# A change to a kernel

A Trainium2 kernel in raw Bass. Each change is traced through the code before it is run; then its result is given, and at the end why.

## The inputs

The reference program's inputs, by name, type and shape:

~~~text
x: float32 [6250, 256]
src: int32 [106250]
dst: int32 [106250]
edge_type_16: int32 [106250]
edge_weight1: float32 [106250, 1]
L0_gnn_weight: float32 [16, 256, 256]
L0_gnn_gate_weight: float32 [16, 256, 1]
L0_ffn_router_w: float32 [8, 256]
L0_ffn_w1: float32 [8, 256, 256]
L0_ffn_b1: float32 [8, 256]
L0_ffn_w2: float32 [8, 256, 256]
L0_ffn_b2: float32 [8, 256]
~~~

## The kernel

This version passes the check below. Parts that the changes do not touch are left out, as marked.

~~~python
import concourse.bass as bass
from concourse import mybir
from contextlib import ExitStack
FP32 = mybir.dt.float32
I32 = mybir.dt.int32
ALU = mybir.AluOpType
ACT = mybir.ActivationFunctionType
AX = mybir.AxisListType
N, E, R, F = 6250, 106250, 16, 256
P = 128
KH = F // P
EXP = 8
TILES = -(-N // P)
LAST_ROWS = N - (TILES - 1) * P
BATCH = 2 * P
BATCHES = -(-N // BATCH)
NPAD = BATCHES * BATCH
GROUP = 4 * P
GPI = 8
GROUPS = -(-E // GROUP)
ROUNDS = GROUPS // GPI
FULL = E // GROUP
REST = E - FULL * GROUP
WIN = 128
AGGW = NPAD + WIN
THIRD = (8, 16)
SLOTS = 4
EPS = 1e-5
RSQRT_MAGIC = float(0x5F3759DF)
assert GROUPS == ROUNDS * GPI and P < FULL < 2 * P
class Chain:
    def __init__(self, engine, sem, base=0):
        self.engine, self.sem, self.base, self.n = engine, sem, base, 0
    def __call__(self, instruction):
        instruction.then_inc(self.sem, 1)
        self.n += 1
        self.engine.wait_ge(self.sem, self.base + self.n)
def build(nc, x, src, dst, etype, eweight, gw, ggate, router, w1, b1, w2, b2, out):
    assert GPI * 4 * F == R * F * 2
    table = nc.dram_tensor("message_table", (N * R, F), FP32, kind="Internal").ap()
    group_dram = nc.dram_tensor("group_numbers", (2 * P, 2), FP32, kind="Internal").ap()
    ctx = ExitStack()
    with ctx:
        def sb(name, shape, dt=FP32):
            return ctx.enter_context(nc.sbuf_tensor(name, shape, dt))
        def sem(name):
            return ctx.enter_context(nc.semaphore(name))
        res = sb("res", [P, 2 * BATCHES, F])
# ... lines 49 to 54 left out
        w1s = sb("w1s", [P, EXP, KH, F])
        w2s = sb("w2s", [P, EXP, KH, F])
        b2s = sb("b2s", [EXP, F])
# ... lines 58 to 77 left out
        S = sb("S", [P, SLOTS, 4, WIN])
        red = sb("red", [P, 2])
        span = sb("span", [P, 2, 2])
        acc = sb("acc", [P, 2, F])
        grow = acc[0:1, :, :].rearrange("o u f -> o (u f)").rearrange("o (g k) -> o g k", k=2)
        scan = sb("scan", [1, 2, 64])
        half = sb("half", [1, 2, GPI // 2 * ROUNDS])
        low_tab = sb("low_tab", [1, GROUPS], I32)
        extra_tab = sb("extra_tab", [1, ROUNDS], I32)
        ready_tab = sb("ready_tab", [1, 64], I32)
        aggS = hT[:, :, :, :].rearrange("p u h q -> p (u h q)").rearrange("p (h n) -> p h n", h=KH)
        tokS = hn
        xT = sb("xT", [P, KH, BATCH])
        hid = sb("hid", [P, 2, KH, BATCH])
        lg = sb("lg", [P, 2, EXP])
        pr = sb("pr", [P, 2, EXP])
        comb = sb("comb", [P, 2, EXP])
        cmp = sb("cmp", [P, 2, EXP, EXP])
        cmp2 = sb("cmp2", [P, 2, EXP, EXP])
        lower = sb("lower", [P, EXP, EXP])
        col = sb("col", [P, 2])
        combT = sb("combT", [EXP, 2, P])
        bank = [ctx.enter_context(nc.psum_tensor(f"bank{n}", [P, 512], FP32)) for n in range(8)]
        x_in = [sem(f"x_in{n}") for n in range(5)]
        small_in, b2_in, raw_in, grow_in = sem("small_in"), sem("b2_in"), sem("raw_in"), sem("grow_in")
# ... lines 103 to 123 left out
        relu_ok, agg_tr, tok_chain, tok_ok, tok_tr, xT_ok = (
            sem("relu_ok"), sem("agg_tr"), sem("tok_chain"), sem("tok_ok"), sem("tok_tr"), sem("xT_ok"))
        logit_mm, exp_ready, exp_ok, route_chain = (
            sem("logit_mm"), sem("exp_ready"), sem("exp_ok"), sem("route_chain"))
        comb_ok = sem("comb_ok")
        comb_tr, combT_ok, bias_mm, acc_init = sem("comb_tr"), sem("combT_ok"), sem("bias_mm"), sem("acc_init")
        h_mm, hid_ok, y_mm, y_added = sem("h_mm"), sem("hid_ok"), sem("y_mm"), sem("y_added")
        out_done, acc_free = sem("out_done"), sem("acc_free")
        hold = sem("hold")
        block = ctx.enter_context(nc.Block())
        @block.sync
        def _(sp):
            def load_x(n, t0, t1):
                sp.dma_start(res[:, t0:t1, :], x[t0 * P:t1 * P, :].rearrange("(t p) f -> p t f", p=P)
                             ).then_inc(x_in[n], 16)
# ... lines 139 to 162 left out
            sp.wait_ge(res_zero, 1)
            sp.dma_start(res[0:LAST_ROWS, TILES - 1, :], x[(TILES - 1) * P:N, :]).then_inc(x_in[4], 16)
            sp.dma_start(b2s[:, :], b2).then_inc(b2_in, 16)
            def write_half(slot, q2, node, count, rows_n=P):
                sp.wait_ge(evac_act, count)
                sp.wait_ge(evac_dve, count)
                span_ = R * F // 2
                dstv = table[bass.ds(node * R, rows_n * R), :].rearrange("(n r) f -> n (r f)", r=R)
                sp.dma_start(dstv[:, q2 * span_:(q2 + 1) * span_], rows[0:rows_n, slot, q2 * span_:(q2 + 1) * span_]
                             ).then_inc(table_out[slot], 16)
            def write_tiles(i0, i1):
                with sp.Fori(i0, i1) as i:
                    write_half(0, 0, i * (2 * P), i * 8 + 4)
                    write_half(0, 1, i * (2 * P), i * 8 + 6)
                    write_half(1, 0, i * (2 * P) + P, i * 8 + 8)
                    sp.wait_ge(table_out[0], i * 32 + 32)
                    sp.sem_inc(rows_free, 1)
                    write_half(1, 1, i * (2 * P) + P, i * 8 + 10)
                    sp.wait_ge(table_out[1], i * 32 + 32)
                    sp.sem_inc(rows_free, 1)
# ... lines 183 to 190 left out
            write_half(0, 1, (TILES - 1) * P, (TILES - 1) * 4 + 6, LAST_ROWS)
            sent = sp.alloc_register("sent")
            sp.reg_mov(sent, 0)
            sp.sem_inc(acc_free, 1)
            sp.wait_ge(tabs_ok, 1)
            with sp.Fori(0, ROUNDS) as i:
                lo = sp.value_load(ready_tab[0:1, bass.ds(i, 1)], min_val=0, max_val=BATCHES)
                hi = sp.value_load(ready_tab[0:1, bass.ds(i + 1, 1)], min_val=0, max_val=BATCHES)
                first = sp.snap((lo < 1) * 1 + lo, min_val=0, max_val=BATCHES)
                with sp.If(first < hi):
                    with sp.Fori(first, hi):
                        b = sp.snap(sent, min_val=0, max_val=BATCHES - 2)
                        sp.wait_ge(y_added, b * (2 * EXP) + (2 * EXP + 2))
                        sp.dma_start(out[bass.ds(b * BATCH, BATCH), :].rearrange("(u p) f -> p u f", p=P),
                                     acc[:, :, :]).then_inc(out_done, 16)
                        sp.wait_ge(out_done, b * 16 + 16)
                        sp.sem_inc(acc_free, 1)
                        sp.reg_add(sent, sent, 1)
            sp.wait_ge(y_added, BATCHES * 2 * EXP + 2)
            left = N - (BATCHES - 1) * BATCH
            for u in range(2):
                n0 = (BATCHES - 1) * BATCH + u * P
                n1 = min(n0 + P, N)
                if n1 > n0:
                    sp.dma_start(out[n0:n1, :], acc[0:n1 - n0, u, :]).then_inc(out_done, 16)
            sp.wait_ge(out_done, 16 * (BATCHES - 1) + 16 * (-(-left // P)))
        @block.gpsimd
        def _(pool):
            chain = Chain(pool, pool_chain)
            chain(pool.memset(small[:, :], 0.0))
            pool.sem_inc(small_zero, 1)
            chain(pool.memset(ident[:, :], 0.0))
            pool.affine_select(out=ident[:, :], in_=ident[:, :], compare_op=ALU.not_equal, fill=1.0, base=0,
                               pattern=[[-1, P]], channel_multiplier=1).then_inc(ident_ok, 1)
            pool.memset(raw[:, 0, 1, :].bitcast(I32), 0)
            pool.memset(raw[:, 1, 1, :].bitcast(I32), NPAD - 1)
            pool.memset(raw[:, 2, 1, :].bitcast(I32), 0)
            pool.memset(raw[:, 3, 1, :], 0.0).then_inc(raw_zero, 1)
            pool.iota(iotai[:, :], pattern=[[1, WIN]], base=0, channel_multiplier=0).then_inc(iota_ok, 1)
            pool.wait_ge(iota_ok, 1)
            pool.tensor_copy(iota[:, :], iotai[:, :]).then_inc(iota_ok, 1)
            chain(pool.memset(lower[:, :, :], 1.0))
            chain(pool.affine_select(out=lower[:, :, :], in_=lower[:, :, :], compare_op=ALU.is_gt, fill=0.0, base=0,
                                     pattern=[[1, EXP], [-1, EXP]], channel_multiplier=0))
            pool.wait_ge(span_ok, 1)
            chain(pool.tensor_copy(raw[:, 1, :, :], raw[:, 1, :, :].bitcast(I32)))
            for b in range(2):
                chain(pool.tensor_scalar(raw[:, 1, b, :], raw[:, 1, b, :], span[:, b, 0:1], None, ALU.subtract))
            chain(pool.tensor_scalar(raw[:, 0, :, :], raw[:, 0, :, :].bitcast(I32), float(R), None, ALU.mult))
            chain(pool.tensor_copy(raw[:, 2, :, :], raw[:, 2, :, :].bitcast(I32)))
            pool.tensor_tensor(raw[:, 0, :, :], raw[:, 0, :, :], raw[:, 2, :, :], ALU.add
                               ).then_inc(edges_ok, 1)
            pool.dma_start(group_dram.rearrange("(b q) k -> q b k", q=P), span[:, :, :]).then_inc(span_out, 16)
            pool.wait_ge(span_out, 16)
            pool.dma_start(grow[:, :, :], group_dram.rearrange("(o g) k -> o g k", o=1)).then_inc(grow_in, 16)
            pool.wait_ge(edge_ev[0], 3)
            pool.wait_ge(edge_ev[1], 3)
            pool.wait_ge(table_out[0], 32 * (TILES // 2 + 1))
            pool.wait_ge(table_out[1], 32 * (TILES // 2))
            pool.sem_inc(hold, 1)
            passes = pool.alloc_register("passes")
            pool.reg_mov(passes, 0)
            with pool.Fori(0, ROUNDS // 2) as i:
                for h in range(2):
                    extra = pool.value_load(extra_tab[0:1, bass.ds(i * 2 + h, 1)], min_val=0, max_val=NPAD // WIN)
                    p = pool.snap(passes, min_val=0, max_val=1 << 20)
                    pool.wait_ge(seg_mm, p * GPI + 1)
                    pool.sem_inc(hold, 1)
                    pool.tensor_copy(idx[:, h, :], keyT[:, bass.ds(i * (2 * GPI) + h * GPI, GPI), :].rearrange("p g j -> p (g j)")
                                     ).then_inc(idx_ok, 1)
                    pool.wait_ge(idx_ok, i * 2 + (h + 1))
                    for r in range(GPI):
                        pool.wait_ge(seg_mm, p * GPI + (r + 1))
                        pool.sem_inc(turn_free, 1)
                        for j in range(4):
                            pool.indirect_dma_start(
                                out=ring[:, r * 4 + j, :], out_offset=None, in_=table[:, :],
                                in_offset=bass.IndirectOffsetOnAxis(ap=idx[:, h, r * 4 + j:r * 4 + j + 1], axis=0),
                            ).then_inc(gathered[r], 16)
                    pool.reg_add(passes, passes, extra + 1)
        @block.scalar
        def _(act):
# ... lines 273 to 278 left out
            def copy_hT(u, t):
                act.wait_ge(tr_done, t + 3)
                act.wait_ge(mm_done, t * 8 + 8)
                act.activation(hT[:, u, :, :], bank[4 + u][:, 0:KH * P].rearrange("p (h q) -> p h q", h=KH), ACT.Copy
                               ).then_inc(hT_ok, 1)
            def gates_and_rows(u, t):
                act.wait_ge(gate_mm, t + 1)
                act.wait_ge(rows_free, t + 1)
                act.activation(gate[:, u, :], bank[6][:, 0:R], ACT.Sigmoid).then_inc(gate_ok, 1)
                act.wait_ge(gate_ok, t + 2)
                for k in range(4):
# ... lines 290 to 297 left out
            def part1(i0, i1):
                with act.Fori(i0, i1) as i:
                    copy_hT(1, i * 2 + 1)
                    gates_and_rows(0, i * 2)
                    copy_hT(0, i * 2 + 2)
                    gates_and_rows(1, i * 2 + 1)
            part1(0, THIRD[1])
            for n, dst_ in ((0, keyT), (2, relT), (4, wT)):
                act.wait_ge(edge_tr, n + 1)
                act.activation(dst_[:, 0:P, :].rearrange("p g j -> p j g"),
                               bank[7][:, :].rearrange("p (j g) -> p j g", j=4), ACT.Copy).then_inc(edge_ev[0], 1)
            part1(THIRD[1], TILES // 2)
            gates_and_rows(0, TILES - 1)
            act.sem_inc(hid_ok, 2)
            act.wait_ge(tabs_ok, 1)
            done = act.alloc_register("batches")
            act.reg_mov(done, 0)
            mixed = act.alloc_register("mixed")
            act.reg_mov(mixed, 0)
            def experts(b):
                for e in range(EXP):
                    act.wait_ge(h_mm, b * EXP + (e + 1))
                    act.wait_ge(y_mm, b * EXP + (e + 1))
                    for h in range(KH):
                        ins = act.activation(hid[:, e % 2, h, :], bank[2 + e % 2][:, h * BATCH:(h + 1) * BATCH],
                                             ACT.Gelu, bias=smallT[:, 0, 64 + e * KH + h:65 + e * KH + h])
                    ins.then_inc(hid_ok, 1)
            with act.Fori(0, ROUNDS) as i:
                lo = act.value_load(ready_tab[0:1, bass.ds(i, 1)], min_val=0, max_val=BATCHES)
                hi = act.value_load(ready_tab[0:1, bass.ds(i + 1, 1)], min_val=0, max_val=BATCHES)
                with act.If(lo < hi):
                    with act.Fori(lo, hi):
                        f = act.snap(done, min_val=0, max_val=BATCHES - 1)
                        with act.If(f > 0):
# ... lines 332 to 334 left out
                        act.activation(xT[:, :, :], bank[6][:, :].rearrange("p (h n) -> p h n", h=KH), ACT.Copy
                                       ).then_inc(xT_ok, 1)
                        act.wait_ge(exp_ready, f + 1)
                        act.activation(pr[:, :, :], lg[:, :, :], ACT.Exp).then_inc(exp_ok, 1)
                        act.reg_add(done, done, 1)
            experts(BATCHES - 1)
        @block.vector
        def _(dve):
            dve.sem_inc(evac_dve, 2)
            dve.memset(res[:, TILES - 1:2 * BATCHES, :], 0.0).then_inc(res_zero, 1)
            def rstd_of(chain, width):
                v, y, t = var[:, 0:width], rstd[:, 0:width], tmp[:, 0:width]
                chain(dve.tensor_scalar(v, mv[:, 0:width, 1], EPS, None, ALU.add))
                chain(dve.tensor_scalar(ybits[:, 0:width], v.bitcast(I32), 1, None, ALU.arith_shift_right))
                chain(dve.tensor_scalar(y.bitcast(I32), ybits[:, 0:width], -1.0, RSQRT_MAGIC, ALU.mult, ALU.add))
                for _ in range(3):
                    chain(dve.tensor_tensor(t, y, y, ALU.mult))
                    chain(dve.tensor_tensor(t, t, v, ALU.mult))
                    chain(dve.tensor_scalar(t, t, -0.5, 1.5, ALU.mult, ALU.add))
                    chain(dve.tensor_tensor(y, y, t, ALU.mult))
            def stats(chain, tile):
                for u in range(2):
                    dve.sem_inc(hold, 1)
                    chain(dve.bn_stats(stat[:, u, :], tile(u)))
                for u in range(2):
                    dve.sem_inc(hold, 1)
                    chain(dve.bn_aggr(mv[:, u, :], stat[:, u, :]))
                rstd_of(chain, 2)
            def norm_pair(chain, t):
                for u in range(2):
                    dve.wait_ge(tr_done, t + (1 + u))
                    dve.sem_inc(hold, 1)
                    dve.tensor_scalar(hn[:, u, :], res[:, bass.ds(t + u, 1), :].rearrange("p o f -> p (o f)"),
                                      mv[:, u, 0:1], rstd[:, u:u + 1], ALU.subtract, ALU.mult).then_inc(ln_pair, 1)
            def rows_of(t):
                return lambda u: res[:, bass.ds(t + u, 1), :].rearrange("p o f -> p (o f)")
            def evacuate(u, t, k):
                q = 2 * k + 1
                dve.wait_ge(mm_done, t * 8 + (q + 17))
                dve.tensor_tensor(rows[:, u, 2 * q * F:(2 * q + 2) * F].rearrange("p (r f) -> p r f", r=2),
                                  bank[q % 4][:, :].rearrange("p (r f) -> p r f", r=2),
                                  gate[:, u, 2 * q:2 * q + 2].unsqueeze(2).to_broadcast([P, 2, F]), ALU.mult
                                  ).then_inc(evac_dve, 1)
            LINKS = 4 + 3 + 12
# ... lines 379 to 400 left out
            dve.wait_ge(raw_in, 12 * 16)
            dve.tensor_reduce(span[:, :, 0], raw[:, 1, :, :].bitcast(I32), AX.X, ALU.min).then_inc(span_ok2, 1)
            dve.tensor_reduce(red[:, :], raw[:, 1, :, :].bitcast(I32), AX.X, ALU.max).then_inc(span_ok2, 1)
            dve.wait_ge(span_ok2, 2)
            dve.tensor_tensor(span[:, :, 1], red[:, :], span[:, :, 0], ALU.subtract).then_inc(span_ok, 1)
            dve.wait_ge(x_in[2], 16)
            dve.wait_ge(x_in[3], 16)
            part1(THIRD[0], THIRD[1])
            chain = Chain(dve, tab_chain)
            dve.wait_ge(grow_in, 16)
            lows, spans = grow[0:1, 0:GROUPS, 0], grow[0:1, 0:GROUPS, 1]
            chain(dve.tensor_copy(low_tab[0:1, :], lows))
            def over_groups(v, k, op):
                a = v.rearrange("o (r g) -> o r g", g=GPI)
                n = GPI // 2
                dst_ = half[0:1, k, :].rearrange("o (r g) -> o r g", g=n)
                chain(dve.tensor_tensor(dst_, a[:, :, 0:n], a[:, :, n:2 * n], op))
                while n > 1:
                    n //= 2
                    chain(dve.tensor_tensor(dst_[:, :, 0:n], dst_[:, :, 0:n], dst_[:, :, n:2 * n], op))
                return dst_[:, :, 0]
            widest = over_groups(spans, 0, ALU.max)
            chain(dve.tensor_scalar(extra_tab[0:1, :], widest, 1.0 / WIN, 0.5 / WIN - 0.5, ALU.mult, ALU.add))
            lowest = over_groups(lows, 1, ALU.min)
            chain(dve.memset(scan[0:1, :, :], float(NPAD)))
            chain(dve.tensor_copy(scan[0:1, 0, 0:ROUNDS - 1], lowest[:, 1:ROUNDS]))
            step, k = 1, 0
            while step < ROUNDS:
                chain(dve.tensor_tensor(scan[0:1, 1 - k, 0:ROUNDS], scan[0:1, k, 0:ROUNDS],
                                         scan[0:1, k, step:step + ROUNDS], ALU.min))
                step, k = 2 * step, 1 - k
            chain(dve.memset(ready_tab[0:1, :], 0))
            chain(dve.tensor_scalar(ready_tab[0:1, 1:1 + ROUNDS], scan[0:1, k, 0:ROUNDS], 1.0 / BATCH,
                                     0.5 / BATCH - 0.5, ALU.mult, ALU.add))
            dve.sem_inc(tabs_ok, 1)
            for n, dst_ in ((1, keyT), (3, relT), (5, wT)):
                dve.wait_ge(edge_tr, n + 1)
                dve.tensor_copy(dst_[:, P:GROUPS, :].rearrange("p g j -> p j g"),
                                bank[6][:, :].rearrange("p (j g) -> p j g", j=4)[:, :, 0:GROUPS - P]).then_inc(edge_ev[1], 1)
            dve.wait_ge(x_in[4], 16)
            part1(THIRD[1], TILES // 2)
# ... lines 442 to 447 left out
            dve.sem_inc(added, 2)
            dve.sem_inc(shifted, 1)
            dve.sem_inc(y_added, 2)
            dve.wait_ge(tabs_ok, 1)
            dve.wait_ge(iota_ok, 2)
            dve.wait_ge(edge_ev[0], 3)
            dve.wait_ge(edge_ev[1], 3)
            dve.wait_ge(agg_zero, 1)
            passes = dve.alloc_register("passes")
            done = dve.alloc_register("batches")
            base = dve.alloc_register("base")
            lows_r = [dve.alloc_register(f"low{r}") for r in range(GPI)]
            dve.reg_mov(passes, 0)
            dve.reg_mov(done, 0)
            mixed = dve.alloc_register("mixed")
            dve.reg_mov(mixed, 0)
            def experts(b):
                dve.wait_ge(bias_mm, b + 1)
                dve.wait_ge(acc_free, b + 1)
                dve.tensor_tensor(acc[:, :, :], bank[7][:, :].rearrange("p (u f) -> p u f", u=2),
                                  res[:, bass.ds(b * 2, 2), :], ALU.add).then_inc(acc_init, 1)
                dve.wait_ge(acc_init, b + 1)
                for e in range(EXP):
                    dve.wait_ge(y_mm, b * EXP + (e + 3))
                    for u in range(2):
                        dve.wait_ge(y_added, b * (2 * EXP) + (2 * e + u + 1))
                        dve.scalar_tensor_tensor(acc[:, u, :], bank[4 + e % 2][:, u * F:(u + 1) * F],
                                                 comb[:, u, e:e + 1], acc[:, u, :], ALU.mult, ALU.add
                                                 ).then_inc(y_added, 1)
            TOK_LINKS = 1 + LINKS
            ROUTE_LINKS = 2 + 2 + 5 + 5
            def tokens(f):
                c = Chain(dve, tok_chain, f * TOK_LINKS)
                pair = res[:, bass.ds(f * 2, 2), :]
                dve.wait_ge(agg_tr, f + 2)
                chain_in = dve.tensor_tensor(pair, bank[6][:, :].rearrange("p (u f) -> p u f", u=2), pair, ALU.add)
                c(chain_in)
                stats(c, rows_of(f * 2))
                for u in range(2):
                    dve.tensor_scalar(tokS[:, u, :], rows_of(f * 2)(u), mv[:, u, 0:1], rstd[:, u:u + 1],
                                      ALU.subtract, ALU.mult).then_inc(tok_ok, 1)
                assert c.n == TOK_LINKS
                dve.wait_ge(tok_ok, f * 3 + 2)
                dve.tensor_tensor(pair, pair, tokS[:, :, :], ALU.add).then_inc(tok_ok, 1)
            def route(f):
                c = Chain(dve, route_chain, f * ROUTE_LINKS)
                dve.wait_ge(logit_mm, f + 1)
                L = bank[7][:, 0:2 * EXP].rearrange("p (u e) -> p u e", u=2)
                c(dve.tensor_reduce(col[:, :], L, AX.X, ALU.max))
                dve.tensor_tensor(lg[:, :, :], L, col[:, :].unsqueeze(2).to_broadcast([P, 2, EXP]), ALU.subtract
                                  ).then_inc(exp_ready, 1)
                dve.wait_ge(exp_ok, f + 1)
                c(dve.tensor_reduce(col[:, :], pr[:, :, :], AX.X, ALU.add))
                c(dve.reciprocal(col[:, :], col[:, :]))
                c(dve.tensor_tensor(pr[:, :, :], pr[:, :, :], col[:, :].unsqueeze(2).to_broadcast([P, 2, EXP]), ALU.mult))
                pj = pr[:, :, :].unsqueeze(2).to_broadcast([P, 2, EXP, EXP])
                pe_ = pr[:, :, :].unsqueeze(3).to_broadcast([P, 2, EXP, EXP])
                low_ = lower[:, :, :].unsqueeze(1).to_broadcast([P, 2, EXP, EXP])
                c(dve.tensor_tensor(cmp[:, :, :, :], pj, pe_, ALU.is_gt))
                c(dve.tensor_tensor(cmp2[:, :, :, :], pj, pe_, ALU.is_equal))
                c(dve.tensor_tensor(cmp2[:, :, :, :], cmp2[:, :, :, :], low_, ALU.mult))
                c(dve.tensor_tensor(cmp[:, :, :, :], cmp[:, :, :, :], cmp2[:, :, :, :], ALU.add))
                c(dve.tensor_reduce(lg[:, :, :], cmp[:, :, :, :], AX.X, ALU.add))
                c(dve.scalar_tensor_tensor(pr[:, :, :], lg[:, :, :], 1.5, pr[:, :, :], ALU.is_lt, ALU.mult))
                c(dve.tensor_reduce(col[:, :], pr[:, :, :], AX.X, ALU.add))
                c(dve.tensor_scalar(col[:, :], col[:, :], 1e-12, None, ALU.max))
                c(dve.reciprocal(col[:, :], col[:, :]))
                dve.wait_ge(y_added, f * (2 * EXP) + 2)
                dve.wait_ge(comb_tr, f + 1)
                c(dve.tensor_tensor(comb[:, :, :], pr[:, :, :], col[:, :].unsqueeze(2).to_broadcast([P, 2, EXP]), ALU.mult))
                assert c.n == ROUTE_LINKS, c.n
                dve.sem_inc(comb_ok, 1)
            def combT_copy(b):
                dve.wait_ge(comb_tr, b + 2)
                dve.tensor_copy(combT[:, :, :], bank[7][0:EXP, 0:2 * P].rearrange("e (u p) -> e u p", u=2)
                                ).then_inc(combT_ok, 1)
            with dve.Fori(0, ROUNDS) as i:
                extra = dve.value_load(extra_tab[0:1, bass.ds(i, 1)], min_val=0, max_val=NPAD // WIN)
                dve.load(lows_r, low_tab[0:1, bass.ds(i * GPI, GPI)])
                with dve.Fori(0, extra + 1) as w:
                    p = dve.snap(passes, min_val=0, max_val=1 << 20)
                    for r in range(GPI + 1):
                        if r < GPI:
                            g = i * GPI + r
                            dve.wait_ge(shifted, p + 1)
                            dve.wait_ge(seg_mm, p * GPI + (r + 1 + GPI - SLOTS))
                            dve.sem_inc(hold, 1)
                            for j in range(4):
# ... lines 536 to 539 left out
                            ins.then_inc(S_ok, 1)
                        if r >= 1:
                            s = r - 1
                            low_ = dve.snap(lows_r[s], min_val=0, max_val=NPAD - 1)
                            dve.reg_alu(base, low_ + w * WIN, NPAD, ALU.min)
                            to = dve.snap(base, min_val=0, max_val=NPAD)
                            dve.wait_ge(seg_mm, p * GPI + (s + GPI + 1))
                            dve.wait_ge(added, p * GPI + (s + 2))
                            window = aggv[:, :, bass.ds(to, WIN)]
                            dve.tensor_tensor(window, window,
                                              bank[s % 2][:, 0:KH * WIN].rearrange("p (h n) -> p h n", h=KH), ALU.add
                                              ).then_inc(added, 1)
                    dve.wait_ge(S_ok, p * GPI + GPI)
                    dve.sem_inc(hold, 1)
                    moved = relT[:, bass.ds(i * GPI, GPI), :]
                    dve.tensor_scalar(moved, moved, float(WIN), None, ALU.subtract).then_inc(shifted, 1)
                    dve.reg_add(passes, passes, 1)
                lo = dve.value_load(ready_tab[0:1, bass.ds(i, 1)], min_val=0, max_val=BATCHES)
                hi = dve.value_load(ready_tab[0:1, bass.ds(i + 1, 1)], min_val=0, max_val=BATCHES)
                with dve.If(lo < hi):
                    with dve.Fori(lo, hi):
                        f = dve.snap(done, min_val=0, max_val=BATCHES - 1)
                        dve.wait_ge(added, dve.snap(passes, min_val=0, max_val=1 << 20) * GPI + 2)
                        dve.wait_ge(agg_tr, f + 1)
                        dve.sem_inc(hold, 1)
                        dve.tensor_scalar(aggS[:, :, :], aggv[:, :, bass.ds(f * BATCH, BATCH)], 0.0, None, ALU.max
                                          ).then_inc(relu_ok, 1)
                        with dve.If(f > 0):
                            combT_copy(dve.snap(mixed, min_val=0, max_val=BATCHES - 2))
                        tokens(f)
                        with dve.If(f > 0):
                            experts(dve.snap(mixed, min_val=0, max_val=BATCHES - 2))
                            dve.reg_add(mixed, mixed, 1)
                        route(f)
                        dve.reg_add(done, done, 1)
            combT_copy(BATCHES - 1)
            experts(BATCHES - 1)
        @block.tensor
        def _(pe):
# ... lines 579 to 585 left out
            def transposes(u, t):
                pe.wait_ge(ln_pair, t + 1)
                pe.wait_ge(hT_ok, t + 1)
                for h in range(KH):
                    ins = pe.transpose(bank[4 + u][:, h * P:(h + 1) * P], hn[:, u, h * P:(h + 1) * P], ident[:, :])
                ins.then_inc(tr_done, 1)
# ... lines 592 to 607 left out
            def part1(i0, i1):
                with pe.Fori(i0, i1) as i:
                    transposes(1, i * 2 + 1)
                    messages(0, i * 2)
                    transposes(0, i * 2 + 2)
                    messages(1, i * 2 + 1)
# ... lines 614 to 637 left out
            done = pe.alloc_register("batches")
            pe.reg_mov(passes, 0)
            pe.reg_mov(done, 0)
            mixed = pe.alloc_register("mixed")
            pe.reg_mov(mixed, 0)
            def combine_T(b):
                pe.wait_ge(comb_ok, b + 1)
                for u in range(2):
                    ins = pe.transpose(bank[7][0:EXP, u * P:(u + 1) * P], comb[:, u, :], ident[:, :])
                ins.then_inc(comb_tr, 1)
            def experts(b):
                def hidden(e):
                    pe.wait_ge(hid_ok, b * EXP + (e + 1))
                    for m in range(KH):
                        for h in range(KH):
                            ins = pe.matmul(bank[2 + e % 2][:, m * BATCH:(m + 1) * BATCH],
                                            w1s[:, e, h, m * P:(m + 1) * P], xT[:, h, :], start=h == 0, stop=h == KH - 1)
                    ins.then_inc(h_mm, 1)
                def project(e):
                    pe.wait_ge(hid_ok, b * EXP + (e + 3))
                    pe.wait_ge(y_added, b * (2 * EXP) + max(2 * e, 1))
                    for u in range(2):
                        for m in range(KH):
                            ins = pe.matmul(bank[4 + e % 2][:, u * F:(u + 1) * F], hid[:, e % 2, m, u * P:(u + 1) * P],
                                            w2s[:, e, m, :], start=m == 0, stop=m == KH - 1)
                    ins.then_inc(y_mm, 1)
                hidden(0)
                pe.wait_ge(combT_ok, b + 1)
                for u in range(2):
                    ins = pe.matmul(bank[7][:, u * F:(u + 1) * F], combT[:, u, :], b2s[:, :], start=True, stop=True)
                ins.then_inc(bias_mm, 1)
                for e in range(EXP):
                    if e + 1 < EXP:
                        hidden(e + 1)
                    project(e)
            with pe.Fori(0, ROUNDS) as i:
                extra = pe.value_load(extra_tab[0:1, bass.ds(i, 1)], min_val=0, max_val=NPAD // WIN)
                with pe.Fori(0, extra + 1):
                    p = pe.snap(passes, min_val=0, max_val=1 << 20)
                    for r in range(GPI):
                        pe.wait_ge(gathered[r], i * 64 + 64)
                        pe.wait_ge(S_ok, p * GPI + (r + 1))
                        pe.wait_ge(added, p * GPI + (r + 1))
                        for h in range(KH):
                            for j in range(4):
                                ins = pe.matmul(bank[r % 2][:, h * WIN:(h + 1) * WIN], ring[:, r * 4 + j, h * P:(h + 1) * P],
                                                S[:, r % SLOTS, j, :], start=j == 0, stop=j == 3)
                        ins.then_inc(seg_mm, 1)
                    pe.reg_add(passes, passes, 1)
                lo = pe.value_load(ready_tab[0:1, bass.ds(i, 1)], min_val=0, max_val=BATCHES)
                hi = pe.value_load(ready_tab[0:1, bass.ds(i + 1, 1)], min_val=0, max_val=BATCHES)
                with pe.If(lo < hi):
                    with pe.Fori(lo, hi):
                        f = pe.snap(done, min_val=0, max_val=BATCHES - 1)
                        with pe.If(f > 0):
                            combine_T(pe.snap(mixed, min_val=0, max_val=BATCHES - 2))
                        pe.wait_ge(relu_ok, f + 1)
                        for u in range(2):
                            for h in range(KH):
# ... lines 697 to 706 left out
                                                   tokS[:, u, h * P:(h + 1) * P], ident[:, :])
                        ins.then_inc(tok_tr, 1)
                        pe.wait_ge(xT_ok, f + 1)
                        for u in range(2):
                            for h in range(KH):
                                ins = pe.matmul(bank[7][:, u * EXP:(u + 1) * EXP], xT[:, h, u * P:(u + 1) * P],
                                                routerT[:, h, :], start=h == 0, stop=h == KH - 1)
                        ins.then_inc(logit_mm, 1)
                        pe.reg_add(done, done, 1)
            combine_T(BATCHES - 1)
            experts(BATCHES - 1)
_INPUTS = ["x", "src", "dst", "edge_type_16", "edge_weight1", "L0_gnn_weight", "L0_gnn_gate_weight",
           "L0_ffn_router_w", "L0_ffn_w1", "L0_ffn_b1", "L0_ffn_w2", "L0_ffn_b2"]
def kernel(**inputs):
    import numpy as np
    import concourse.bacc as bacc
    from concourse import mybir as mb
    from concourse.bass_utils import run_bass_kernel_spmd as run
    nc = bacc.Bacc("TRN2", target_bir_lowering=False, num_devices=1)
    arrays = {"in_" + k: np.ascontiguousarray(inputs[k]) for k in _INPUTS}
    args = [nc.dram_tensor(k, a.shape, mb.dt.from_np(a.dtype), kind="ExternalInput").ap() for k, a in arrays.items()]
    args.append(nc.dram_tensor("out", (N, F), mb.dt.float32, kind="ExternalOutput").ap())
    build(nc, *args)
    return run(nc, [arrays], core_ids=[0]).results[0]["out"]
~~~

## The check

Each version is built for the chip and then run in the instruction-level simulator with its race detector on. The run must end, and the outputs must be finite and agree with the reference within bounds. A version can fail by a data race, a semaphore race, a deadlock, NaN or inf, wrong values, a read of memory that it has not written, or a refusal by the build. The simulator fills memory that was never written with NaN and refuses most reads of bytes that still belong to an earlier tile.

## Change 1, to the kernel above

~~~diff
--- before.py
+++ after.py
@@ -82,20 +82,20 @@
         grow = acc[0:1, :, :].rearrange("o u f -> o (u f)").rearrange("o (g k) -> o g k", k=2)
         scan = sb("scan", [1, 2, 64])
         half = sb("half", [1, 2, GPI // 2 * ROUNDS])
-        low_tab = sb("low_tab", [1, GROUPS], I32)
-        extra_tab = sb("extra_tab", [1, ROUNDS], I32)
-        ready_tab = sb("ready_tab", [1, 64], I32)
+        tab = sb("tab", [1, ROUNDS, 4 + GPI], I32)
         aggS = hT[:, :, :, :].rearrange("p u h q -> p (u h q)").rearrange("p (h n) -> p h n", h=KH)
         tokS = hn
         xT = sb("xT", [P, KH, BATCH])
         hid = sb("hid", [P, 2, KH, BATCH])
         lg = sb("lg", [P, 2, EXP])
         pr = sb("pr", [P, 2, EXP])
+        rank = sb("rank", [P, 2, EXP])
         comb = sb("comb", [P, 2, EXP])
         cmp = sb("cmp", [P, 2, EXP, EXP])
         cmp2 = sb("cmp2", [P, 2, EXP, EXP])
         lower = sb("lower", [P, EXP, EXP])
         col = sb("col", [P, 2])
+        top = sb("top", [P, 2])
         combT = sb("combT", [EXP, 2, P])
         bank = [ctx.enter_context(nc.psum_tensor(f"bank{n}", [P, 512], FP32)) for n in range(8)]
         x_in = [sem(f"x_in{n}") for n in range(5)]
@@ -125,11 +125,16 @@
             sem("relu_ok"), sem("agg_tr"), sem("tok_chain"), sem("tok_ok"), sem("tok_tr"), sem("xT_ok"))
         logit_mm, exp_ready, exp_ok, route_chain = (
             sem("logit_mm"), sem("exp_ready"), sem("exp_ok"), sem("route_chain"))
-        comb_ok = sem("comb_ok")
-        comb_tr, combT_ok, bias_mm, acc_init = sem("comb_tr"), sem("combT_ok"), sem("bias_mm"), sem("acc_init")
+        comb_ok, top_ok = sem("comb_ok"), sem("top_ok")
+        comb_tr, combT_ok, bias_mm, acc_done = sem("comb_tr"), sem("combT_ok"), sem("bias_mm"), sem("acc_done")
         h_mm, hid_ok, y_mm, y_added = sem("h_mm"), sem("hid_ok"), sem("y_mm"), sem("y_added")
         out_done, acc_free = sem("out_done"), sem("acc_free")
         hold = sem("hold")
+        def round_numbers(engine, i, registers):
+            engine.load(registers, tab[0:1, bass.ds(i, 1), 0:len(registers)].rearrange("o r k -> o (r k)"))
+            return (engine.snap(registers[0], min_val=0, max_val=NPAD // WIN),
+                    engine.snap(registers[1], min_val=0, max_val=BATCHES),
+                    engine.snap(registers[2], min_val=0, max_val=BATCHES))
         block = ctx.enter_context(nc.Block())
         @block.sync
         def _(sp):
@@ -191,22 +196,22 @@
             write_half(0, 1, (TILES - 1) * P, (TILES - 1) * 4 + 6, LAST_ROWS)
             sent = sp.alloc_register("sent")
             sp.reg_mov(sent, 0)
+            row = [sp.alloc_register(f"row{k}") for k in range(4)]
             sp.sem_inc(acc_free, 1)
             sp.wait_ge(tabs_ok, 1)
             with sp.Fori(0, ROUNDS) as i:
-                lo = sp.value_load(ready_tab[0:1, bass.ds(i, 1)], min_val=0, max_val=BATCHES)
-                hi = sp.value_load(ready_tab[0:1, bass.ds(i + 1, 1)], min_val=0, max_val=BATCHES)
+                _, lo, hi = round_numbers(sp, i, row)
                 first = sp.snap((lo < 1) * 1 + lo, min_val=0, max_val=BATCHES)
                 with sp.If(first < hi):
                     with sp.Fori(first, hi):
                         b = sp.snap(sent, min_val=0, max_val=BATCHES - 2)
-                        sp.wait_ge(y_added, b * (2 * EXP) + (2 * EXP + 2))
+                        sp.wait_ge(acc_done, b + 2)
                         sp.dma_start(out[bass.ds(b * BATCH, BATCH), :].rearrange("(u p) f -> p u f", p=P),
                                      acc[:, :, :]).then_inc(out_done, 16)
                         sp.wait_ge(out_done, b * 16 + 16)
                         sp.sem_inc(acc_free, 1)
                         sp.reg_add(sent, sent, 1)
-            sp.wait_ge(y_added, BATCHES * 2 * EXP + 2)
+            sp.wait_ge(acc_done, BATCHES + 1)
             left = N - (BATCHES - 1) * BATCH
             for u in range(2):
                 n0 = (BATCHES - 1) * BATCH + u * P
@@ -252,7 +257,8 @@
             pool.reg_mov(passes, 0)
             with pool.Fori(0, ROUNDS // 2) as i:
                 for h in range(2):
-                    extra = pool.value_load(extra_tab[0:1, bass.ds(i * 2 + h, 1)], min_val=0, max_val=NPAD // WIN)
+                    extra = pool.value_load(tab[0:1, bass.ds(i * 2 + h, 1), 0:1].rearrange("o r k -> o (r k)"),
+                                            min_val=0, max_val=NPAD // WIN)
                     p = pool.snap(passes, min_val=0, max_val=1 << 20)
                     pool.wait_ge(seg_mm, p * GPI + 1)
                     pool.sem_inc(hold, 1)
@@ -312,6 +318,7 @@
             act.wait_ge(tabs_ok, 1)
             done = act.alloc_register("batches")
             act.reg_mov(done, 0)
+            row = [act.alloc_register(f"row{k}") for k in range(4)]
             mixed = act.alloc_register("mixed")
             act.reg_mov(mixed, 0)
             def experts(b):
@@ -323,8 +330,7 @@
                                              ACT.Gelu, bias=smallT[:, 0, 64 + e * KH + h:65 + e * KH + h])
                     ins.then_inc(hid_ok, 1)
             with act.Fori(0, ROUNDS) as i:
-                lo = act.value_load(ready_tab[0:1, bass.ds(i, 1)], min_val=0, max_val=BATCHES)
-                hi = act.value_load(ready_tab[0:1, bass.ds(i + 1, 1)], min_val=0, max_val=BATCHES)
+                _, lo, hi = round_numbers(act, i, row)
                 with act.If(lo < hi):
                     with act.Fori(lo, hi):
                         f = act.snap(done, min_val=0, max_val=BATCHES - 1)
@@ -409,7 +415,8 @@
             chain = Chain(dve, tab_chain)
             dve.wait_ge(grow_in, 16)
             lows, spans = grow[0:1, 0:GROUPS, 0], grow[0:1, 0:GROUPS, 1]
-            chain(dve.tensor_copy(low_tab[0:1, :], lows))
+            chain(dve.memset(tab[0:1, :, :], 0))
+            chain(dve.tensor_copy(tab[0:1, :, 4:4 + GPI], lows.rearrange("o (r g) -> o r g", g=GPI)))
             def over_groups(v, k, op):
                 a = v.rearrange("o (r g) -> o r g", g=GPI)
                 n = GPI // 2
@@ -420,7 +427,7 @@
                     chain(dve.tensor_tensor(dst_[:, :, 0:n], dst_[:, :, 0:n], dst_[:, :, n:2 * n], op))
                 return dst_[:, :, 0]
             widest = over_groups(spans, 0, ALU.max)
-            chain(dve.tensor_scalar(extra_tab[0:1, :], widest, 1.0 / WIN, 0.5 / WIN - 0.5, ALU.mult, ALU.add))
+            chain(dve.tensor_scalar(tab[0:1, :, 0], widest, 1.0 / WIN, 0.5 / WIN - 0.5, ALU.mult, ALU.add))
             lowest = over_groups(lows, 1, ALU.min)
             chain(dve.memset(scan[0:1, :, :], float(NPAD)))
             chain(dve.tensor_copy(scan[0:1, 0, 0:ROUNDS - 1], lowest[:, 1:ROUNDS]))
@@ -429,9 +436,9 @@
                 chain(dve.tensor_tensor(scan[0:1, 1 - k, 0:ROUNDS], scan[0:1, k, 0:ROUNDS],
                                          scan[0:1, k, step:step + ROUNDS], ALU.min))
                 step, k = 2 * step, 1 - k
-            chain(dve.memset(ready_tab[0:1, :], 0))
-            chain(dve.tensor_scalar(ready_tab[0:1, 1:1 + ROUNDS], scan[0:1, k, 0:ROUNDS], 1.0 / BATCH,
-                                     0.5 / BATCH - 0.5, ALU.mult, ALU.add))
+            for at, count, c in ((0, ROUNDS, 2), (1, ROUNDS - 1, 1)):
+                chain(dve.tensor_scalar(tab[0:1, at:ROUNDS, c], scan[0:1, k, 0:count], 1.0 / BATCH,
+                                        0.5 / BATCH - 0.5, ALU.mult, ALU.add))
             dve.sem_inc(tabs_ok, 1)
             for n, dst_ in ((1, keyT), (3, relT), (5, wT)):
                 dve.wait_ge(edge_tr, n + 1)
@@ -448,6 +455,7 @@
             dve.sem_inc(added, 2)
             dve.sem_inc(shifted, 1)
             dve.sem_inc(y_added, 2)
+            dve.sem_inc(acc_done, 1)
             dve.wait_ge(tabs_ok, 1)
             dve.wait_ge(iota_ok, 2)
             dve.wait_ge(edge_ev[0], 3)
@@ -456,26 +464,29 @@
             passes = dve.alloc_register("passes")
             done = dve.alloc_register("batches")
             base = dve.alloc_register("base")
-            lows_r = [dve.alloc_register(f"low{r}") for r in range(GPI)]
+            row = [dve.alloc_register(f"row{k}") for k in range(4 + GPI)]
             dve.reg_mov(passes, 0)
             dve.reg_mov(done, 0)
             mixed = dve.alloc_register("mixed")
             dve.reg_mov(mixed, 0)
             def experts(b):
-                dve.wait_ge(bias_mm, b + 1)
                 dve.wait_ge(acc_free, b + 1)
-                dve.tensor_tensor(acc[:, :, :], bank[7][:, :].rearrange("p (u f) -> p u f", u=2),
-                                  res[:, bass.ds(b * 2, 2), :], ALU.add).then_inc(acc_init, 1)
-                dve.wait_ge(acc_init, b + 1)
                 for e in range(EXP):
                     dve.wait_ge(y_mm, b * EXP + (e + 3))
                     for u in range(2):
                         dve.wait_ge(y_added, b * (2 * EXP) + (2 * e + u + 1))
+                        before = rows_of(b * 2)(u) if e == 0 else acc[:, u, :]
+                        if e == 0:
+                            dve.sem_inc(hold, 1)
                         dve.scalar_tensor_tensor(acc[:, u, :], bank[4 + e % 2][:, u * F:(u + 1) * F],
-                                                 comb[:, u, e:e + 1], acc[:, u, :], ALU.mult, ALU.add
+                                                 comb[:, u, e:e + 1], before, ALU.mult, ALU.add
                                                  ).then_inc(y_added, 1)
+                dve.wait_ge(bias_mm, b + 1)
+                dve.wait_ge(y_added, b * (2 * EXP) + (2 * EXP + 2))
+                dve.tensor_tensor(acc[:, :, :], acc[:, :, :], bank[7][:, :].rearrange("p (u f) -> p u f", u=2), ALU.add
+                                  ).then_inc(acc_done, 1)
             TOK_LINKS = 1 + LINKS
-            ROUTE_LINKS = 2 + 2 + 5 + 5
+            ROUTE_LINKS = 2 + 6 + 5
             def tokens(f):
                 c = Chain(dve, tok_chain, f * TOK_LINKS)
                 pair = res[:, bass.ds(f * 2, 2), :]
@@ -489,13 +500,15 @@
                 assert c.n == TOK_LINKS
                 dve.wait_ge(tok_ok, f * 3 + 2)
                 dve.tensor_tensor(pair, pair, tokS[:, :, :], ALU.add).then_inc(tok_ok, 1)
+            def shift_logits(f):
+                dve.wait_ge(logit_mm, f + 1)
+                L = bank[7][:, 0:2 * EXP].rearrange("p (u e) -> p u e", u=2)
+                dve.tensor_reduce(top[:, :], L, AX.X, ALU.max).then_inc(top_ok, 1)
+                dve.wait_ge(top_ok, f + 1)
+                dve.tensor_tensor(lg[:, :, :], L, top[:, :].unsqueeze(2).to_broadcast([P, 2, EXP]), ALU.subtract
+                                  ).then_inc(exp_ready, 1)
             def route(f):
                 c = Chain(dve, route_chain, f * ROUTE_LINKS)
-                dve.wait_ge(logit_mm, f + 1)
-                L = bank[7][:, 0:2 * EXP].rearrange("p (u e) -> p u e", u=2)
-                c(dve.tensor_reduce(col[:, :], L, AX.X, ALU.max))
-                dve.tensor_tensor(lg[:, :, :], L, col[:, :].unsqueeze(2).to_broadcast([P, 2, EXP]), ALU.subtract
-                                  ).then_inc(exp_ready, 1)
                 dve.wait_ge(exp_ok, f + 1)
                 c(dve.tensor_reduce(col[:, :], pr[:, :, :], AX.X, ALU.add))
                 c(dve.reciprocal(col[:, :], col[:, :]))
@@ -507,8 +520,8 @@
                 c(dve.tensor_tensor(cmp2[:, :, :, :], pj, pe_, ALU.is_equal))
                 c(dve.tensor_tensor(cmp2[:, :, :, :], cmp2[:, :, :, :], low_, ALU.mult))
                 c(dve.tensor_tensor(cmp[:, :, :, :], cmp[:, :, :, :], cmp2[:, :, :, :], ALU.add))
-                c(dve.tensor_reduce(lg[:, :, :], cmp[:, :, :, :], AX.X, ALU.add))
-                c(dve.scalar_tensor_tensor(pr[:, :, :], lg[:, :, :], 1.5, pr[:, :, :], ALU.is_lt, ALU.mult))
+                c(dve.tensor_reduce(rank[:, :, :], cmp[:, :, :, :], AX.X, ALU.add))
+                c(dve.scalar_tensor_tensor(pr[:, :, :], rank[:, :, :], 1.5, pr[:, :, :], ALU.is_lt, ALU.mult))
                 c(dve.tensor_reduce(col[:, :], pr[:, :, :], AX.X, ALU.add))
                 c(dve.tensor_scalar(col[:, :], col[:, :], 1e-12, None, ALU.max))
                 c(dve.reciprocal(col[:, :], col[:, :]))
@@ -522,8 +535,7 @@
                 dve.tensor_copy(combT[:, :, :], bank[7][0:EXP, 0:2 * P].rearrange("e (u p) -> e u p", u=2)
                                 ).then_inc(combT_ok, 1)
             with dve.Fori(0, ROUNDS) as i:
-                extra = dve.value_load(extra_tab[0:1, bass.ds(i, 1)], min_val=0, max_val=NPAD // WIN)
-                dve.load(lows_r, low_tab[0:1, bass.ds(i * GPI, GPI)])
+                extra, lo, hi = round_numbers(dve, i, row)
                 with dve.Fori(0, extra + 1) as w:
                     p = dve.snap(passes, min_val=0, max_val=1 << 20)
                     for r in range(GPI + 1):
@@ -540,7 +552,7 @@
                             ins.then_inc(S_ok, 1)
                         if r >= 1:
                             s = r - 1
-                            low_ = dve.snap(lows_r[s], min_val=0, max_val=NPAD - 1)
+                            low_ = dve.snap(row[4 + s], min_val=0, max_val=NPAD - 1)
                             dve.reg_alu(base, low_ + w * WIN, NPAD, ALU.min)
                             to = dve.snap(base, min_val=0, max_val=NPAD)
                             dve.wait_ge(seg_mm, p * GPI + (s + GPI + 1))
@@ -554,8 +566,6 @@
                     moved = relT[:, bass.ds(i * GPI, GPI), :]
                     dve.tensor_scalar(moved, moved, float(WIN), None, ALU.subtract).then_inc(shifted, 1)
                     dve.reg_add(passes, passes, 1)
-                lo = dve.value_load(ready_tab[0:1, bass.ds(i, 1)], min_val=0, max_val=BATCHES)
-                hi = dve.value_load(ready_tab[0:1, bass.ds(i + 1, 1)], min_val=0, max_val=BATCHES)
                 with dve.If(lo < hi):
                     with dve.Fori(lo, hi):
                         f = dve.snap(done, min_val=0, max_val=BATCHES - 1)
@@ -565,13 +575,15 @@
                         dve.tensor_scalar(aggS[:, :, :], aggv[:, :, bass.ds(f * BATCH, BATCH)], 0.0, None, ALU.max
                                           ).then_inc(relu_ok, 1)
                         with dve.If(f > 0):
-                            combT_copy(dve.snap(mixed, min_val=0, max_val=BATCHES - 2))
+                            route(dve.snap(mixed, min_val=0, max_val=BATCHES - 2))
                         tokens(f)
                         with dve.If(f > 0):
+                            combT_copy(dve.snap(mixed, min_val=0, max_val=BATCHES - 2))
                             experts(dve.snap(mixed, min_val=0, max_val=BATCHES - 2))
                             dve.reg_add(mixed, mixed, 1)
-                        route(f)
+                        shift_logits(f)
                         dve.reg_add(done, done, 1)
+            route(BATCHES - 1)
             combT_copy(BATCHES - 1)
             experts(BATCHES - 1)
         @block.tensor
@@ -638,6 +650,7 @@
             done = pe.alloc_register("batches")
             pe.reg_mov(passes, 0)
             pe.reg_mov(done, 0)
+            row = [pe.alloc_register(f"row{k}") for k in range(4)]
             mixed = pe.alloc_register("mixed")
             pe.reg_mov(mixed, 0)
             def combine_T(b):
@@ -645,14 +658,17 @@
                 for u in range(2):
                     ins = pe.transpose(bank[7][0:EXP, u * P:(u + 1) * P], comb[:, u, :], ident[:, :])
                 ins.then_inc(comb_tr, 1)
+            def hidden(b, e):
+                pe.wait_ge(hid_ok, b * EXP + (e + 1))
+                for m in range(KH):
+                    for h in range(KH):
+                        ins = pe.matmul(bank[2 + e % 2][:, m * BATCH:(m + 1) * BATCH],
+                                        w1s[:, e, h, m * P:(m + 1) * P], xT[:, h, :], start=h == 0, stop=h == KH - 1)
+                ins.then_inc(h_mm, 1)
+            def first_experts(b):
+                hidden(b, 0)
+                hidden(b, 1)
             def experts(b):
-                def hidden(e):
-                    pe.wait_ge(hid_ok, b * EXP + (e + 1))
-                    for m in range(KH):
-                        for h in range(KH):
-                            ins = pe.matmul(bank[2 + e % 2][:, m * BATCH:(m + 1) * BATCH],
-                                            w1s[:, e, h, m * P:(m + 1) * P], xT[:, h, :], start=h == 0, stop=h == KH - 1)
-                    ins.then_inc(h_mm, 1)
                 def project(e):
                     pe.wait_ge(hid_ok, b * EXP + (e + 3))
                     pe.wait_ge(y_added, b * (2 * EXP) + max(2 * e, 1))
@@ -661,17 +677,18 @@
                             ins = pe.matmul(bank[4 + e % 2][:, u * F:(u + 1) * F], hid[:, e % 2, m, u * P:(u + 1) * P],
                                             w2s[:, e, m, :], start=m == 0, stop=m == KH - 1)
                     ins.then_inc(y_mm, 1)
-                hidden(0)
-                pe.wait_ge(combT_ok, b + 1)
-                for u in range(2):
-                    ins = pe.matmul(bank[7][:, u * F:(u + 1) * F], combT[:, u, :], b2s[:, :], start=True, stop=True)
-                ins.then_inc(bias_mm, 1)
+                combine_T(b)
                 for e in range(EXP):
-                    if e + 1 < EXP:
-                        hidden(e + 1)
                     project(e)
+                    if e + 2 < EXP:
+                        hidden(b, e + 2)
+                    if e == 3:
+                        pe.wait_ge(combT_ok, b + 1)
+                        for u in range(2):
+                            ins = pe.matmul(bank[7][:, u * F:(u + 1) * F], combT[:, u, :], b2s[:, :], start=True, stop=True)
+                        ins.then_inc(bias_mm, 1)
             with pe.Fori(0, ROUNDS) as i:
-                extra = pe.value_load(extra_tab[0:1, bass.ds(i, 1)], min_val=0, max_val=NPAD // WIN)
+                extra, lo, hi = round_numbers(pe, i, row)
                 with pe.Fori(0, extra + 1):
                     p = pe.snap(passes, min_val=0, max_val=1 << 20)
                     for r in range(GPI):
@@ -684,13 +701,11 @@
                                                 S[:, r % SLOTS, j, :], start=j == 0, stop=j == 3)
                         ins.then_inc(seg_mm, 1)
                     pe.reg_add(passes, passes, 1)
-                lo = pe.value_load(ready_tab[0:1, bass.ds(i, 1)], min_val=0, max_val=BATCHES)
-                hi = pe.value_load(ready_tab[0:1, bass.ds(i + 1, 1)], min_val=0, max_val=BATCHES)
                 with pe.If(lo < hi):
                     with pe.Fori(lo, hi):
                         f = pe.snap(done, min_val=0, max_val=BATCHES - 1)
                         with pe.If(f > 0):
-                            combine_T(pe.snap(mixed, min_val=0, max_val=BATCHES - 2))
+                            first_experts(pe.snap(mixed, min_val=0, max_val=BATCHES - 2))
                         pe.wait_ge(relu_ok, f + 1)
                         for u in range(2):
                             for h in range(KH):
@@ -707,13 +722,14 @@
                                                    tokS[:, u, h * P:(h + 1) * P], ident[:, :])
                         ins.then_inc(tok_tr, 1)
                         pe.wait_ge(xT_ok, f + 1)
+                        pe.wait_ge(acc_done, f + 1)
                         for u in range(2):
                             for h in range(KH):
                                 ins = pe.matmul(bank[7][:, u * EXP:(u + 1) * EXP], xT[:, h, u * P:(u + 1) * P],
                                                 routerT[:, h, :], start=h == 0, stop=h == KH - 1)
                         ins.then_inc(logit_mm, 1)
                         pe.reg_add(done, done, 1)
-            combine_T(BATCHES - 1)
+            first_experts(BATCHES - 1)
             experts(BATCHES - 1)
 _INPUTS = ["x", "src", "dst", "edge_type_16", "edge_weight1", "L0_gnn_weight", "L0_gnn_gate_weight",
            "L0_ffn_router_w", "L0_ffn_w1", "L0_ffn_b1", "L0_ffn_w2", "L0_ffn_b2"]
~~~

### Trace

1. Hunks in order.
   - Tables: `low_tab`, `extra_tab` and `ready_tab` become `tab` [1, 26, 12] I32. New `rank` [P,2,8] and `top` [P,2].
   - Semaphores: `acc_init` goes; `top_ok` and `acc_done` come. Helper `round_numbers`.
   - sync: loads a row of `tab`, waits `acc_done` instead of `y_added`. gpsimd: `extra` from `tab`. scalar: row load.
   - vector tables: memset, copy of lows to columns 4..11, extra to column 0, ready counts to columns 2 and 1.
   - vector: `experts` starts from `res` and adds the bias last; `route` loses its head to `shift_logits`; `route(f-1)` moves before `tokens(f)`, `combT_copy` after it; `low_` from `row[4+s]`.
   - tensor: `hidden` is hoisted, `first_experts` does experts 0 and 1, `combine_T` moves into `experts`, bias matmul at e == 3, logits wait `acc_done`.

2. Table contents. GROUPS = 208, ROUNDS = 26. Previously `ready_tab[1+i] = scan[i]`, so lo(i) = scan[i-1], lo(0) = 0, hi(i) = scan[i]. Now `tab[:, 0:26, 2]` takes scan[0:26] and `tab[:, 1:26, 1]` takes scan[0:25]: round 0 has lo 0 from the memset, round 13 has lo scan[12] and hi scan[13], round 25 has scan[24] and scan[25]. Column 3 is loaded into the fourth register and never used; the memset wrote it. Lows: 26 × 8 = 208 values to columns 4..11. Each write goes through `chain`, so memset precedes copy. Values are identical.

3. Do readers see `tab` written? `dve.sem_inc(tabs_ok, 1)` follows the last chain wait. sync, scalar and vector wait `tabs_ok` in print. gpsimd waits `edge_ev[1]` >= 3, which vector raises only after those chain waits. The tensor engine's corresponding wait would be in left-out lines; its printed `pe.value_load(extra_tab...)` stood at the same place. No new exposure there.

4. Is the load legal? `tab[0:1, bass.ds(i, 1), 0:4].rearrange("o r k -> o (r k)")` merges a size-1 dim of step 12 with four elements of step 1. With r = 1 the flat run is simply those four elements, so the pattern is expressible. `load` of a register list is already used on vector; its use on the other engines is new, and the lines show nothing against it. Registers on vector grow from 8 lows to 12 row entries; no limit is printed. lo and hi are snapped before the pass loop and used after it; `row` is rewritten only next round. Space grows by 1248 − 1192 + 64 + 8 = 128 bytes per partition; the total cannot be formed.

5. `route` chain: three links (sum, reciprocal, mult), four for `cmp`/`cmp2`, `rank`, stt, sum, max, reciprocal, comb: 13 = 2 + 6 + 5. The base is f × 13 and calls run 0..23 in the loop, then 24 after it. The assertion holds.

6. Could `lg`, `pr` or `top` be overwritten early? `shift_logits(f)` writes `lg` after `route(f-1)` waited `exp_ok` >= f, so scalar's Exp of f-1 has read it. Scalar rewrites `pr` only at `exp_ready` >= f+1, raised after `route(f-1)` finished with `pr`. `top` is next written after that same `exp_ok`, which followed the reader's own `exp_ready`. The removed waits (`logit_mm`, the `col` link) reappear as `logit_mm` and `top_ok` >= f+1. Closed.

7. Bank 7 has four uses per batch. Logits f wait `acc_done` >= f+1: 1 seeded plus f final adds, so for f = 0 the seed suffices and for f = 12 batch 11's bias read is complete. `shift_logits` reads them; its second read raises `exp_ready`, `route` waits `exp_ok`, then `comb_ok`. `combine_T(b)` waits `comb_ok` >= b+1 before writing. `combT_copy` waits `comb_tr` >= b+2; the bias matmul waits `combT_ok` >= b+1; the final add waits `bias_mm` >= b+1. Every change of owner has a completion wait, so no PSUM collision, which the Trainium skill's PSUM page says raises an error when two engines touch one bank and quadrant together.

8. Does the new order hang? Take f = 1, b = 0. Tensor: hidden 0 and 1 need `hid_ok` 1 and 2, seeded with 2. It then waits `relu_ok` 2, which vector gives before `route(0)`. `route(0)` needs `exp_ok` 1, `y_added` 2 (seed) and `comb_tr` 1. That last seed is unseen, but `combT_copy`'s b+2 implies it, and the wait itself is unchanged. The agg transposes, in left-out lines, let `tokens` past `agg_tr`; `combine_T(0)` has `comb_ok` 1. Projects 0 and 1 need `hid_ok` 3 and 4 from scalar, and `y_added` 1 and 2. Project 2 needs `y_added` 4, from vector's expert 0, issued after `combT_copy`, which needs only `comb_tr`. After project 3 the tensor engine needs `combT_ok`, already raised. Vector's expert loop then ends, and its final add needs `bias_mm`, raised after project 3 and hidden 5. Logits then see `acc_done` 2. No circle. The position of the `experts` call in tensor's left-out lines is not printed; the copy of xT by scalar fits it.

9. Banks 2 and 3. `hidden(b, e+2)` waits `hid_ok` >= 8b+e+3, meaning scalar's Gelu e has finished with bank 2+e%2: for e = 0, 2 + 8b + 1. The last is e = 5, hidden 7. `hid[e%2]` is rewritten by scalar only at `y_mm` 8b+e+1, unchanged. Is bank 3 free of vector's part-one evacuations at hidden(0,1), now no longer behind `combT_ok`? sync's table writes wait `evac_dve`, gpsimd waits `table_out`, and tensor waits `gathered` first. Closed.

10. `acc`. For e = 0 the first operand is `res` rows b*2+u. Their last write raises `tok_ok`, which leads through `tok_tr`, `xT_ok` and `logit_mm` to vector's own wait, so the read is ordered. Writing `acc` waits `acc_free` >= b+1: seed 1 plus one per stored batch, each raised after `out_done`. e = 1, u = 0 waits `y_added` 16b+3, so e = 0, u = 0 has landed. The final add waits 16b+18 = 2 + 16(b+1), all sixteen. sync waits `acc_done` b+2, and at the end 26 for 25 batches: 1 + 25. The final add has one PSUM input, legal on VectorE per the Trainium skill's PSUM page, which allows at most one. The SBUF operands of the stt start at partition 0.

11. `comb` is rewritten by `route(b)` after `y_added` 16b+2 (experts of b-1 complete) and `comb_tr` b+1 (its transpose read). `combT` is rewritten after vector itself waited `bias_mm` b. xT for f is written after tok transposes, behind all of tensor's `hidden` work for b. The sum merely moves the bias to the end; rounding changes only.

12. Weighing. No fault survives. The riskiest new access is the late bias in bank 7 against the next logits, closed by `pe.wait_ge(acc_done, f + 1)`. Residual risk is the builder's handling of the multi-register loads and the unseen placement in tensor's loop. The forecast is a pass.

Verdict before the run: it passes the check (chance of passing: 84 in 100).

### Result

The version passed the check.

## Why change 1 passed

A near version failed with a data race:

~~~text
PsumBankConflict: PSUM bank conflict (core 0): PE WRITE(bank7) and the earlier DVE READ(bank7) both use PSUM bank 7, partitions 0-31, and nothing orders them: the earlier instruction is DVE instruction #951 and engine PE is only synchronized with DVE instructions through #946.
Prior Instruction I-2450 : DVE TensorTensor wait:S[y_added]>=R[DVE_tmp_2447] out=[dt.float32@acc_set:[[512, 128], [1, 512]]] in=[dt.float32@acc_set:[[512, 128], [1, 512]], dt.float32@bank7_set:[[512, 128], [1, 512]]] op=AluOpType.add  update:S[acc_done]++1
[cut]
~~~

From that version to this one:

~~~diff
--- before.py
+++ after.py
@@ -206,5 +206,5 @@
                     with sp.Fori(first, hi):
                         b = sp.snap(sent, min_val=0, max_val=BATCHES - 2)
-                        sp.wait_ge(acc_done, b + 1)
+                        sp.wait_ge(acc_done, b + 2)
                         sp.dma_start(out[bass.ds(b * BATCH, BATCH), :].rearrange("(u p) f -> p u f", p=P),
                                      acc[:, :, :]).then_inc(out_done, 16)
@@ -212,5 +212,5 @@
                         sp.sem_inc(acc_free, 1)
                         sp.reg_add(sent, sent, 1)
-            sp.wait_ge(acc_done, BATCHES)
+            sp.wait_ge(acc_done, BATCHES + 1)
             left = N - (BATCHES - 1) * BATCH
             for u in range(2):
@@ -456,4 +456,5 @@
             dve.sem_inc(shifted, 1)
             dve.sem_inc(y_added, 2)
+            dve.sem_inc(acc_done, 1)
             dve.wait_ge(tabs_ok, 1)
             dve.wait_ge(iota_ok, 2)
@@ -722,4 +723,5 @@
                         ins.then_inc(tok_tr, 1)
                         pe.wait_ge(xT_ok, f + 1)
+                        pe.wait_ge(acc_done, f + 1)
                         for u in range(2):
                             for h in range(KH):
~~~

The riskiest spot is bank 7. The change moves the bias to the end of vector's `experts`, so the last bank 7 read of batch f-1 is the add that increments `acc_done`. In loop trip f vector issues that add after `tokens(f)`, while the tensor engine's logits matmul for f also writes bank 7. `pe.wait_ge(xT_ok, f + 1)` leads back, through waits in left-out lines, to `tokens(f)`, before the add, and not to the add.

The line that orders them is `pe.wait_ge(acc_done, f + 1)`. With `dve.sem_inc(acc_done, 1)` the count is 1 plus f adds, so trip 0 passes on the seed and trip f waits for the add of f-1.

The near version lacks both lines. Its message names the add (`op=AluOpType.add`, `update:S[acc_done]++1`) as the prior read. PE is synchronized only through #946, five short of #951. The count fits: `project(7)` waits `y_added` 16b+14, twelve of the sixteen adds; four more and the bias add follow. The PE write is cut from the message; it is likely the logits matmul.

The rule comes from the message: two engines on one bank and partitions need an order. The PSUM page says a chip raises an error when two engines touch one bank and quadrant at the same time; not run.

The trace in hindsight. The forecast was right. Step 7 decided it: it found the bank 7 turn-over and the wait `acc_done` >= f+1 with the correct counts, and step 12 named that line. One count in step 7 is off: "Bank 7 has four uses per batch"; the printed lines fill it three times, by the logits, by `combine_T` and by the bias matmul, the three that the step then follows. The 26 rounds, 13 chain links, 128 bytes and 26 for `acc_done` recount correctly. Step 10's "the first operand is `res`" is also off: in the printed call `before` comes last, as the operand that is added. Step 8, on where `experts` is called, step 10, on `tok_ok` leading through `tok_tr` to `xT_ok`, and step 11, on xT behind all `hidden` work, rested on left-out lines. The pass settles the space, and in the simulator the multi-register loads, the merged `tab` pattern and the absence of a hang.

To carry over. When the last read of a shared PSUM bank is moved later on one engine, check that the next writer's wait covers that very read, not an earlier instruction of the same engine, and that the semaphore's seed lets the first trip through.
